# A change to a kernel

A Trainium2 kernel in raw Bass. Each change is traced through the code before it is run; then its result is given, and at the end why.

## The inputs

The reference program's inputs, by name, type and shape:

~~~text
L0_attn_x: float32 [2, 1024, 128]
L0_attn_Wq: float32 [128, 128]
L0_attn_Wk: float32 [128, 128]
L0_attn_Wv: float32 [128, 128]
L0_attn_Wbeta: float32 [128, 32]
L0_attn_bbeta: float32 [32]
L0_attn_Wo: float32 [128, 128]
L0_attn_bo: float32 [128]
L0_attn_ln_gamma: float32 [128]
L0_attn_ln_beta: float32 [128]
L0_ffn_router_w: float32 [8, 128]
L0_ffn_w1: float32 [8, 128, 512]
L0_ffn_w2: float32 [8, 512, 128]
L0_c: float32 [2, 128]
L0_wmod: float32 [128, 768]
~~~

## The kernel

This version passes the check below. Parts that the changes do not touch are left out, as marked.

~~~python
import numpy as np
import concourse.bass as bass
from concourse import mybir
from contextlib import ExitStack
F32 = mybir.dt.float32
BF16 = mybir.dt.bfloat16
U32 = mybir.dt.uint32
ALU = mybir.AluOpType
ACT = mybir.ActivationFunctionType
AX = mybir.AxisListType
P = 128
B, S, DM = 2, 1024, 128
H, DH, C = 16, 8, 2
HC = H * C
ROPE_HALF = DH // 2
NE, FF = 8, 512
TOPK = 2
NTOK = B * S
PAIRS = NTOK * TOPK
CAP = int(1.25 * PAIRS / NE) + 1
LN_EPS = 1e-5
DEN_EPS = 1e-6
TG = 4
GPB = S // (TG * P)
GROUPS = B * GPB
BLK = 32
BPT = P // BLK
SUB = 8
NSUB = BLK // SUB
HG = 4
NHG = H // HG
E1 = DH + 1
HALF = H // 2
SW = HALF * E1
HP = BLK // (C * DH)
PW = HP * E1
NB = TG * BPT
GT = TG * P
RW = DM + 2
CM = CAP - 1
CT = CM // P
ARENA = 24064
ROWS = 12 * 512
CH = (CT + 1) // 2 * P
NHALF = [(0, CH), (CH, CAP - CH)]
FT = FF // P
# ... lines 47 to 53 left out
NCONST = _at
WALL = 3 * DM + HC
ROWV = 3 * DM + HC
def constants():
# ... lines 58 to 82 left out
    tab = lambda f: np.tile(f(ang).astype(np.float32).reshape(S // P, P, ROPE_HALF).transpose(1, 0, 2).reshape(P, -1), (1, B))
# ... lines 84 to 90 left out
OUT_ORDER = list(range(GROUPS))
POOL_OUT = OUT_ORDER[1::4]
VECTOR_OUT = [g for g in OUT_ORDER if g not in POOL_OUT]
class Event:
    def __init__(self, sem, per, ahead):
        self.sem, self.per, self.ahead = sem, per, per if ahead else 0
    def now(self, step, k=None):
        return step * self.per + (self.ahead + (self.per if k is None else k))
    def before(self, step, k=None):
        assert self.ahead
        return step * self.per + (self.per if k is None else k)
class Part:
    def __init__(self, g, step, lo, hi, banks):
        self.g, self.step, self.lo, self.hi = g, step, lo, hi
        self.n = hi - lo
        self.tiles = range(lo, hi)
        self.T_y, self.T_o, self.T_n, self.T_l, self.T_h = banks
        self.stats = 2 * (2 * lo + 1) if lo else 0
def program(nc, x_d, wall_d, wo_d, rows_d, rwt_d, w1_d, w2_d, ct_d, wmod_d, const_d, bo_d, out_d):
    x_v = x_d.rearrange("b (g t p) c -> (b g) p t c", t=TG, p=P)
    out_v = out_d.rearrange("b (g t p) c -> (b g) p t c", t=TG, p=P)
    disp_d = nc.dram_tensor("dispatched", [ROWS, RW], F32, kind="Internal").ap()
    pair_d = nc.dram_tensor("pair_out", [PAIRS, DM], F32, kind="Internal").ap()
    pair_v = pair_d.rearrange("(g t p k) c -> g p t (k c)", t=TG, p=P, k=TOPK)
    def w1_v(e):
        return w1_d[bass.ds(e, 1), :, :].rearrange("e p f -> p (e f)")
    def w2_v(e):
        return w2_d[bass.ds(e, 1), :, :].rearrange("e (f p) h -> p (e f) h", p=P)
    ctx = ExitStack()
    with ctx:
        def sb(name, shape, dt=F32):
            return ctx.enter_context(nc.sbuf_tensor(name, shape, dt))
        def sem(name):
            return ctx.enter_context(nc.semaphore(name))
        ahead_of = {"dve": [], "act": [], "pe": [], "pool": [], "sp": []}
        def event(name, per, ahead=None):
            e = Event(sem(name), per, ahead)
            if ahead:
                ahead_of[ahead].append(e)
            return e
        const = sb("const", [P, NCONST])
        K = {n: const[:, s] for n, s in COL.items()}
# ... lines 133 to 156 left out
        def carver():
            at = [0]
            def carve(*shape):
                n = int(np.prod(shape))
                v = arena[:, at[0]:at[0] + n]
                at[0] += n
                assert at[0] <= ARENA
                names = "abcd"[:len(shape)]
                return v.rearrange(f"p ({' '.join(names)}) -> p {' '.join(names)}", **dict(zip(names, shape)))
            return carve
        carve = carver()
        X = sb("X", [P, GROUPS, TG * DM])
# ... lines 169 to 203 left out
        kT = sb("kT", [P, GT])
# ... lines 205 to 255 left out
        ps = ctx.enter_context(nc.psum_tensor("ps", [P, 8, 512], F32))
# ... lines 257 to 319 left out
        fqx_done = event("fqx_done", 1)
        kT_done = event("kT_done", 1)
        fkT_done = event("fkT_done", 1)
        qiT_done = event("qiT_done", 2)
        sd_group = event("sd_head_groups", NHG * TG, "pe")
# ... lines 325 to 381 left out
        def made(n, a):
            return 2 * (n - 1) + a + 1
        def whole(g):
            return Part(g, g, 0, TG, (T6, T7, T4, T4, T5))
        half_a = Part(GROUPS - 1, GROUPS - 1, 0, TG // 2, (T4, T5, T4, T4, T5))
        half_b = Part(GROUPS - 1, GROUPS, TG // 2, TG, (T6, T7, T6, T6, T7))
        def rope_table(name, g):
            v = K[name].rearrange("p (g t d) -> p g t d", g=GROUPS, t=TG)[:, bass.ds(g, 1), :, :]
            return v.rearrange("p g t d -> p (g t) d").unsqueeze(2).to_broadcast([P, TG, 2 * H, ROPE_HALF])
        def row_bank(u, a):
            return ps[:, 4 + (u * CT + a) % 4, :]
        def output_gate(g):
            return gate_b[:].rearrange("p b g c -> p (b g) c")[:, g:g + 1, :].to_broadcast([P, TG, DM])
        block = ctx.enter_context(nc.Block())
        def apart(eng):
            eng.sem_inc(s_apart, 1)
        def start_ahead(eng, who):
            for e in ahead_of[who]:
                eng.sem_inc(e.sem, e.ahead)
# ... lines 401 to 427 left out
            def slots(e):
                return disp_d[bass.ds(e * CAP, CM), :].rearrange("(p a) c -> p (a c)", a=CT)
# ... lines 430 to 432 left out
            def next_slots(u, i):
                sp.wait_ge(bT_ps[u].sem, bT_ps[u].now(i))
                sp.wait_ge(meta_done[u].sem, meta_done[u].now(i))
                sp.dma_start(xb[:, u, :, :].rearrange("p a c -> p (a c)"), slots(i * 2 + (u + 2))).then_inc(xb_in[u].sem, 16)
            def outs_gone(u, i):
                sp.wait_ge(osc[u].sem, osc[u].now(i))
                sp.sem_inc(outs_left[u].sem, 1)
# ... lines 440 to 467 left out
        def _(pool):
# ... lines 469 to 475 left out
            def inv_std(p, n):
                pool.wait_ge(stats_b.sem, stats_b.now(p.g, p.stats + (n + 1) * (2 * p.n + 1)))
                g_.tensor_tensor(rstd[:, 0, p.lo:p.hi], ve[:, 0, p.lo:p.hi], half_neg[:, 0, p.lo:p.hi], ALU.pow).then_inc(rstd_done.sem, 1)
            def gated_rows(p):
                pool.wait_ge(row_done.sem, row_done.now(p.step, 1))
                g_.tensor_tensor(gh[:, p.lo:p.hi], row[:, p.lo:p.hi, 0, 0:DM], group_table(gate_b, p.g, p.n), ALU.mult).then_inc(gh_done.sem, 1)
# ... lines 482 to 492 left out
            def group_table(v, g, tiles=TG):
                return v[:].rearrange("p b g c -> p (b g) c")[:, bass.ds(g, 1), :].to_broadcast([P, tiles, DM])
            def rows_of(v, g):
                return v[:, bass.ds(g, 1), :].rearrange("p g (t c) -> p (g t) c", c=DM)
            def rope_products(g):
                pool.wait_ge(raw_done.sem, raw_done.now(g))
                uv = raw[:, :, 0:2 * DM].rearrange("p t (h r d) -> p t h r d", r=2, d=ROPE_HALF)
                g_.tensor_tensor(m3[:], uv[:, :, :, 0, :], rope_table("sin", g), ALU.mult).then_inc(rope_b.sem, 1)
                g_.tensor_tensor(m4[:], uv[:, :, :, 1, :], rope_table("cos", g), ALU.mult).then_inc(rope_b.sem, 1)
            def residual_bias(g):
                pool.wait_ge(n1_done.sem, n1_done.now(g))
                pool.wait_ge(s_tables, 3)
                x_ = rows_of(X, g)
                g_.tensor_tensor(x_, x_, group_table(attn_b, g), ALU.add).then_inc(xb_done.sem, 1)
            def query_factors(g):
                pool.wait_ge(ex_done.sem, ex_done.now(g))
                g_.tensor_tensor(fq[:], ex[:, 0:TG * HC].unsqueeze(2).to_broadcast([P, TG * HC, NSUB]),
                                 K["qmask"].unsqueeze(1).to_broadcast([P, TG * HC, NSUB]), ALU.mult).then_inc(fq_done.sem, 1)
            def keys_decayed(g):
                pool.wait_ge(phi_done.sem, phi_done.now(g))
                for t in range(TG):
                    f = ex[:, (2 * TG + t) * HC:(2 * TG + t + 1) * HC].rearrange("p (h c) -> p h c", c=C)
                    g_.tensor_tensor(ks[:, t], phi[:, t, H:2 * H, :].unsqueeze(2).to_broadcast([P, H, C, DH]),
                                     f.unsqueeze(3).to_broadcast([P, H, C, DH]), ALU.mult).then_inc(ks_done.sem, 1)
            def mask_scores(g, t):
                pool.wait_ge(s_copied.sem, s_copied.now(g, t + 1))
                if t >= 2:
                    pool.wait_ge(w_done.sem, w_done.now(g, t - 1))
                else:
                    pool.wait_ge(w_done.sem, w_done.before(g, TG - 1 + t))
                g_.tensor_tensor(s_mk[:, t % 2], s_sb[:, t % 2].rearrange("p a (h t) -> p (a h) t", t=BLK),
                                 K["causal"].unsqueeze(1).to_broadcast([P, H, BLK]), ALU.mult).then_inc(s_masked.sem, 1)
            def mask_states(g, t):
                pool.wait_ge(st_done.sem, st_done.now(g, made(BPT * t + BPT - 1, 1)))
                if t >= 2:
                    pool.wait_ge(att_ps.sem, att_ps.now(g, t - 1))
                else:
                    pool.wait_ge(att_ps.sem, att_ps.before(g, TG - 1 + t))
                pairs = [P, BPT * 2, SW // PW, PW]
                g_.tensor_tensor(sbd[:, t % 2].rearrange("p j a (h w) -> p (j a) h w", w=PW),
                                 state[:, BPT * t:BPT * (t + 1)].rearrange("p j a w -> p (j a) w").unsqueeze(2).to_broadcast(pairs),
                                 K["smask"].rearrange("p (h w) -> p h w", w=PW).unsqueeze(1).to_broadcast(pairs), ALU.mult).then_inc(sbd_done.sem, 1)
            def pool_body(g, more):
                n = g + 1
                mask_scores(g, 2)
                mask_states(g, 2)
                if more:
                    rope_products(n)
                mask_scores(g, 3)
                mask_states(g, 3)
                if more:
                    query_factors(n)
                    residual_bias(n)
                    pool.wait_ge(u_ps.sem, u_ps.now(g))
                    keys_decayed(n)
                if more:
                    inv_std(whole(g), 0)
                    mask_scores(n, 0)
                    inv_std(whole(g), 1)
                    mask_states(n, 0)
                    mask_scores(n, 1)
                    gated_rows(whole(g))
                    mask_states(n, 1)
                    dispatch(whole(g))
                else:
                    inv_std(half_a, 0)
                    inv_std(half_a, 1)
                    inv_std(half_b, 0)
                    inv_std(half_b, 1)
                    dispatch(half_a)
                    dispatch(half_b)
                    gated_rows(half_a)
                    gated_rows(half_b)
            for n, at in enumerate((slice(1, 2), slice(2, GROUPS + 1))):
                pool.wait_ge(stats_a.sem, stats_a.now(0 if n == 0 else GROUPS - 1))
                g_.tensor_tensor(rstd[:, at], ve[:, at], half_neg[:, at], ALU.pow).then_inc(s_rstd, 1)
            pool.wait_ge(s_const, 16)
            rope_products(0)
            query_factors(0)
            keys_decayed(0)
            mask_scores(0, 0)
            mask_states(0, 0)
            mask_scores(0, 1)
            mask_states(0, 1)
            residual_bias(0)
            with pool.Fori(0, GROUPS - 1) as g:
                pool_body(g, True)
            pool_body(GROUPS - 1, False)
            with pool.Fori(0, NE // 2) as i:
                for u in range(2):
                    for a in range(CT):
                        pool.wait_ge(r_done[u].sem, r_done[u].now(i, a + 1))
                        apart(pool)
                        pool.indirect_dma_start(pair_d, bass.IndirectOffsetOnAxis(ap=meta[:, u, a, 0:1].bitcast(U32), axis=0),
                                                orow[:, u, a, :], None, bounds_check=PAIRS - 1, oob_is_err=False).then_inc(osc[u].sem, 16)
            pool.wait_ge(s_lastR, 2)
            pool.indirect_dma_start(pair_d, bass.IndirectOffsetOnAxis(ap=lastx[:, DM:DM + 1].bitcast(U32), axis=0),
                                    lastR[:], None, bounds_check=PAIRS - 1, oob_is_err=False).then_inc(s_lastS, 16)
            for n, g in enumerate(POOL_OUT):
                pool.wait_ge(s_yb[g], 16)
                g_.tensor_tensor(ys[:, g], yb[:, g, :, 0, :], yb[:, g, :, 1, :], ALU.add).then_inc(s_pys, 1)
                pool.wait_ge(s_pys, n + 1)
                g_.tensor_tensor(ys[:, g], ys[:, g], output_gate(g), ALU.mult).then_inc(s_pyg, 1)
                pool.wait_ge(s_pyg, n + 1)
                g_.tensor_tensor(yo[:, g].rearrange("p t c -> p (t c)"), ys[:, g].rearrange("p t c -> p (t c)"), X[:, g], ALU.add).then_inc(s_pyo, 1)
        @block.scalar
        def _(act):
            a_ = nc.scalar
            act.preload_act_table_set("natural_log_exp_and_others")
            start_ahead(act, "act")
            act.wait_ge(s_cs, 1)
            a_.activation(c_e[:], c_s[:], ACT.Exp, scale=-1.0).then_inc(s_ce, 1)
            def layer_input(g):
                act.wait_ge(n1T.sem, n1T.now(g))
                act.wait_ge(s_modc_sb, 3)
                a_.activation(hT[:], T4, ACT.Identity, bias=modc[:, 0, bass.ds(g, 1)], scale=modc[:, 1, bass.ds(g, 1)]).then_inc(hT_done.sem, 1)
            def projections(g):
                for t in range(TG):
                    act.wait_ge(proj.sem, proj.now(g, t + 1))
                    a_.copy(raw[:, t, :], ps[:, 5 - t % 2, 0:WALL]).then_inc(raw_done.sem, 1)
            def softplus(g):
                act.wait_ge(zclamp.sem, zclamp.now(g))
                a_.activation(ze[:], zl[:], ACT.Exp, scale=-1.0).then_inc(zexp.sem, 1)
                act.wait_ge(zexp.sem, zexp.now(g))
                a_.activation(zn[:], ze[:], ACT.Ln, bias=1.0).then_inc(zln.sem, 1)
            def factors(g):
                act.wait_ge(expo_ps.sem, expo_ps.now(g))
                for i in range(NSUB):
                    f = a_.activation(fk[:].rearrange("p t h i -> p (t h) i")[:, :, i], T5[:, i * TG * HC:(i + 1) * TG * HC],
                                      ACT.Exp, bias=K["kbias"][:, i:i + 1])
                f.then_inc(fk_done.sem, 1)
                a_.activation(ex[:], T4[:, 0:3 * TG * HC + TG * 2 * BPT], ACT.Exp, scale=-1.0).then_inc(ex_done.sem, 1)
            def feature_exp(g):
                act.wait_ge(rmin_done.sem, rmin_done.now(g))
                a_.activation(rexp[:], rmin[:], ACT.Exp).then_inc(rexp_done.sem, 1)
            def query_factors_T(g):
                act.wait_ge(tfq.sem, tfq.now(g))
                for j in range(HG):
                    f = a_.mul(fqx[:, :, :, j, :].rearrange("p t b s -> p (t b) s"),
                               T5.rearrange("p (n s) -> p n s", s=BLK), K["hmask"][:, j:j + 1])
                f.then_inc(fqx_done.sem, 1)
            def keys_T(g):
                act.wait_ge(tk.sem, tk.now(g))
                a_.copy(kT[:], T4).then_inc(kT_done.sem, 1)
            def values(g):
                act.wait_ge(s_dms, 1)
                act.wait_ge(raw_done.sem, raw_done.now(g))
                a_.copy(v1[:, :, :, 0:DH], raw[:, :, 2 * DM:3 * DM].rearrange("p t (h d) -> p t h d", d=DH)).then_inc(v1_done.sem, 1)
                act.wait_ge(v1_done.sem, v1_done.now(g))
                for j in range(BPT):
                    a_.mul(vx[:, :, j, :], v1[:].rearrange("p t h e -> p t (h e)"), K["blk"][:, j:j + 1]).then_inc(vx_done.sem, 1)
            def queries_T(g):
                for a, bank in enumerate((T4, T5)):
                    act.wait_ge(tqi.sem, tqi.now(g, a + 1))
                    a_.copy(qiT[:, a, :], bank).then_inc(qiT_done.sem, 1)
            def copy_scores(g, t):
                act.wait_ge(sd_group.sem, sd_group.now(g, NHG * (t + 1)))
                if t >= 2:
                    act.wait_ge(s_masked.sem, s_masked.now(g, t - 1))
                else:
                    act.wait_ge(s_masked.sem, s_masked.before(g, TG - 1 + t))
                a_.copy(s_sb[:, t % 2], S_ps).then_inc(s_copied.sem, 1)
            def output_T(p):
                act.wait_ge(yT_ps.sem, yT_ps.now(p.step))
                a_.copy(yT[:, p.lo * P:p.hi * P], p.T_y[:, p.lo * P:p.hi * P]).then_inc(yT_done.sem, 1)
            def second_input(p):
                act.wait_ge(n2T.sem, n2T.now(p.step))
                at = bass.ds(p.g, 1)
                a_.activation(h2T[:, p.lo * P:p.hi * P], p.T_n[:, p.lo * P:p.hi * P], ACT.Identity, bias=modc[:, 2, at], scale=modc[:, 3, at]).then_inc(h2T_done.sem, 1)
            def pair_rows(p):
                act.wait_ge(h2_ps.sem, h2_ps.now(p.step))
                act.wait_ge(rows_left.sem, rows_left.before(p.g))
                for k in range(TOPK):
                    a_.copy(row[:, p.lo:p.hi, k, 0:DM], p.T_h.rearrange("p (t c) -> p t c", c=DM)[:, p.lo:p.hi]).then_inc(row_done.sem, 1)
            def gap(p):
                act.wait_ge(dl_done.sem, dl_done.now(p.step))
                a_.activation(de[:, p.lo:p.hi], dl[:, p.lo:p.hi], ACT.Exp).then_inc(de_done.sem, 1)
            def act_body(g, more):
                n = g + 1
                act.wait_ge(o_ps.sem, o_ps.before(g))
                act.wait_ge(hT_done.sem, hT_done.now(g))
                a_.activation(h_keep[:], hT[:], ACT.Identity, bias=bo_col[:], scale=1.0).then_inc(keep_done.sem, 1)
                if more:
                    act.wait_ge(keep_done.sem, keep_done.now(g))
                    layer_input(n)
                copy_scores(g, 2)
                if more:
                    projections(n)
                    softplus(n)
                copy_scores(g, 3)
                if more:
                    factors(n)
                    feature_exp(n)
                    query_factors_T(n)
                    keys_T(n)
                    act.wait_ge(att_ps.sem, att_ps.now(g))
                    values(n)
                if more:
                    output_T(whole(g))
                    queries_T(n)
                    copy_scores(n, 0)
                    second_input(whole(g))
                    copy_scores(n, 1)
                    pair_rows(whole(g))
                    gap(whole(g))
                else:
                    output_T(half_a)
                    second_input(half_a)
                    output_T(half_b)
                    pair_rows(half_a)
                    gap(half_a)
                    second_input(half_b)
                    pair_rows(half_b)
                    gap(half_b)
            act.wait_ge(s_bo, 16)
            layer_input(0)
            projections(0)
            softplus(0)
            act.wait_ge(s_const, 16)
            factors(0)
            feature_exp(0)
            query_factors_T(0)
            keys_T(0)
            values(0)
            queries_T(0)
            copy_scores(0, 0)
            copy_scores(0, 1)
            with act.Fori(0, GROUPS - 1) as g:
                act_body(g, True)
            act_body(GROUPS - 1, False)
            act.preload_act_table(ACT.Silu)
            with act.Fori(0, NE // 2) as i:
                for u in range(2):
                    for f in range(FT):
                        for n, (c0, cn) in enumerate(NHALF):
                            k = 2 * f + n
                            act.wait_ge(up_ps[u].sem, up_ps[u].now(i, k + 1))
                            if k == 0:
                                act.wait_ge(r_ps[u].sem, r_ps[u].before(i))
                            a_.activation(hid[:, u, f, c0:c0 + cn], ps[:, k % 4, 0:cn], ACT.Silu).then_inc(hid_done[u].sem, 1)
        @block.vector
        def _(dve):
            v_ = nc.vector
            v_.memset(fill[:], 0.0).then_inc(s_fillms, 1)
            v_.memset(zero[:], 0.0).then_inc(s_fillms, 1)
            dve.wait_ge(s_fillms, 2)
            v_.memset(fill[:, :, DM:DM + 1], 1e9).then_inc(s_fillms, 1)
            v_.memset(v1[:, :, :, DH:E1], 1.0).then_inc(s_dms, 1)
            v_.memset(pre[:], 0.0).then_inc(s_dms, 1)
            start_ahead(dve, "dve")
            dve.wait_ge(s_dms, 2)
            v_.memset(state[:, 0], 0.0).then_inc(s_state0, 1)
            def layernorm(src, at, done, first, lo=0, hi=TG, ready=None):
                for t in range(lo, hi):
                    if ready:
                        dve.wait_ge(*ready(t))
                    v_.bn_stats(st6[:, at, t, :], src[:, t, :]).then_inc(done, 1)
                for t in range(lo, hi):
                    dve.wait_ge(done, first + (t - lo + 1))
                    apart(dve)
                    v_.bn_aggr(mv[:, at, t, :], st6[:, at, t, :]).then_inc(done, 1)
                dve.wait_ge(done, first + 2 * (hi - lo))
                v_.tensor_scalar(ve[:, at, lo:hi], mv[:, at, lo:hi, 1], LN_EPS, None, ALU.add).then_inc(done, 1)
            def rows_of(v, g):
                return v[:, bass.ds(g, 1), :].rearrange("p g (t c) -> p (g t) c", c=DM)
            def statistics(g):
                dve.wait_ge(s_x if g else s_x0, 16)
                layernorm(rows_of(X, g), g + 1, stats_a.sem, g * (2 * TG + 1))
            def normalised(g):
                dve.wait_ge(s_rstd, 1 if isinstance(g, int) else 2)
                at = bass.ds(g + 1, 1)
                for t in range(TG):
                    v_.tensor_scalar(n1[:, t, :], rows_of(X, g)[:, t, :], mv[:, at, t, 0:1].rearrange("p a o -> p (a o)"),
                                     rstd[:, at, t], ALU.subtract, ALU.mult).then_inc(n1_done.sem, 1)
            def decay_logits(g):
                dve.wait_ge(raw_done.sem, raw_done.now(g))
                v_.tensor_tensor(zn[:], raw[:, :, 3 * DM:WALL], vecs[:, 3 * DM:ROWV].unsqueeze(1).to_broadcast([P, TG, HC]), ALU.add).then_inc(zadd.sem, 1)
                dve.wait_ge(zadd.sem, zadd.now(g))
                v_.tensor_scalar(zl[:], zn[:], -30.0, None, ALU.max).then_inc(zclamp.sem, 1)
            def rope_products(g):
                uv = raw[:, :, 0:2 * DM].rearrange("p t (h r d) -> p t h r d", r=2, d=ROPE_HALF)
                v_.tensor_tensor(m1[:], uv[:, :, :, 0, :], rope_table("cos", g), ALU.mult).then_inc(rope_a.sem, 1)
                v_.tensor_tensor(m2[:], uv[:, :, :, 1, :], rope_table("sin", g), ALU.mult).then_inc(rope_a.sem, 1)
            def rates(g):
                dve.wait_ge(zln.sem, zln.now(g))
                v_.tensor_scalar(rate[:], zn[:], float(-np.log(0.999)), float(-np.log(0.001)), ALU.max, ALU.min).then_inc(rate_done.sem, 1)
                dve.wait_ge(rate_done.sem, rate_done.now(g))
            def block_rates(g):
                dve.wait_ge(sum_ps.sem, sum_ps.now(g))
                v_.tensor_tensor(sums[:], T4[:, 448:448 + BPT].unsqueeze(1).to_broadcast([P, TG * 2, BPT]),
                                 K["tile_half"].rearrange("p (a b) -> p a b", b=BPT), ALU.mult).then_inc(sums_done.sem, 1)
# ... lines 784 to 796 left out
                dve.wait_ge(ex_done.sem, ex_done.now(g))
                for t in range(TG):
                    f = ex[:, (TG + t) * HC:(TG + t + 1) * HC].rearrange("p (h c) -> p h c", c=C)
                    v_.tensor_tensor(qi[:, t], phi[:, t, 0:H, :].unsqueeze(2).to_broadcast([P, H, C, DH]),
                                     f.unsqueeze(3).to_broadcast([P, H, C, DH]), ALU.mult).then_inc(qi_done.sem, 1)
            def queries_T(g):
                dve.wait_ge(tq.sem, tq.now(g))
                for j in range(HG):
                    f = v_.tensor_scalar(qx[:, :, :, j, :].rearrange("p t b s -> p (t b) s"),
                                         T4.rearrange("p (n s) -> p n s", s=BLK), K["hmask"][:, j:j + 1], None, ALU.mult)
                f.then_inc(qx_done.sem, 1)
            def factors_T(g):
                dve.wait_ge(tfk.sem, tfk.now(g))
                v_.tensor_copy(fkT[:], T5).then_inc(fkT_done.sem, 1)
            def kept_decays(g):
                dve.wait_ge(ex_done.sem, ex_done.now(g))
                v_.tensor_copy(dec[:], ex[:, 3 * TG * HC:3 * TG * HC + TG * 2 * BPT]).then_inc(dec_done.sem, 1)
            def states(g, t, first=False):
                dve.wait_ge(u_ps.sem, u_ps.now(g, t + 1))
                for j in range(BPT):
                    n = BPT * t + j
                    for a in range(2):
                        if n:
                            dve.wait_ge(st_done.sem, st_done.now(g, made(n, a)))
                        elif first:
                            dve.wait_ge(s_state0, 1)
                            dve.wait_ge(dec_done.sem, dec_done.now(g))
                        else:
                            dve.wait_ge(carry_done.sem, carry_done.now(g - 1))
                            dve.wait_ge(dec_done.sem, dec_done.now(g))
                        if n == NB - 1 and a == 0:
                            dve.wait_ge(sbd_done.sem, sbd_done.now(g, 1))
                        at = (2 * t + a) * BPT + j
                        v_.scalar_tensor_tensor(state[:, (n + 1) % NB, a, :], state[:, n, a, :], dec[:, at:at + 1],
                                                U_ps[:, a, j, :], ALU.mult, ALU.add).then_inc(st_done.sem, 1)
            def gated(g, t):
                dve.wait_ge(sd_group.sem, sd_group.now(g, NHG * (t + 1)))
                dve.wait_ge(s_masked.sem, s_masked.now(g, t + 1))
                if t >= 2:
                    dve.wait_ge(att_ps.sem, att_ps.now(g, t - 1))
                else:
                    dve.wait_ge(att_ps.sem, att_ps.before(g, TG - 1 + t))
                v_.tensor_tensor(wts[:, t % 2].rearrange("p (a h) t -> p a (h t)", a=2), s_mk[:, t % 2].rearrange("p (a h) t -> p a (h t)", a=2),
                                 D_ps, ALU.mult).then_inc(w_done.sem, 1)
            def normed(g, t):
                dve.wait_ge(att_ps.sem, att_ps.now(g, t + 1))
                ov_ = O_ps.rearrange("p (h e) -> p h e", e=E1)
                v_.tensor_scalar(den[:, t, :], ov_[:, :, DH], DEN_EPS, None, ALU.add).then_inc(den_done.sem, 1)
                dve.wait_ge(den_done.sem, den_done.now(g, t + 1))
                v_.reciprocal(rden[:, t, :], den[:, t, :]).then_inc(rden_done.sem, 1)
                dve.wait_ge(rden_done.sem, rden_done.now(g, t + 1))
                v_.tensor_tensor(y[:, t], ov_[:, :, 0:DH], rden[:, t, :].unsqueeze(2).to_broadcast([P, H, DH]), ALU.mult).then_inc(y_done.sem, 1)
            def own_norm(p):
                dve.wait_ge(o_ps.sem, o_ps.now(p.step))
                layernorm(p.T_o.rearrange("p (t c) -> p t c", c=DM), 0, stats_b.sem, stats_b.now(p.g, p.stats), p.lo, p.hi)
                ag = attn_g[:].rearrange("p b g c -> p (b g) c")[:, bass.ds(p.g, 1), :].rearrange("p a c -> p (a c)")
                for t in p.tiles:
                    v_.scalar_tensor_tensor(z3[:, t, :], p.T_o[:, t * P:(t + 1) * P], mv[:, 0, t, 0:1], ag, ALU.subtract, ALU.mult).then_inc(z3_done.sem, 1)
                dve.wait_ge(rstd_done.sem, rstd_done.now(p.step, 1))
                dve.wait_ge(xb_done.sem, xb_done.now(p.g))
                for t in p.tiles:
                    dve.wait_ge(z3_done.sem, z3_done.now(p.g, t + 1))
                    v_.scalar_tensor_tensor(x2[:, t, :], z3[:, t, :], rstd[:, 0, t:t + 1], rows_of(X, p.g)[:, t, :], ALU.mult, ALU.add).then_inc(x2_done.sem, 1)
            def second_statistics(p):
                layernorm(x2, 0, stats_b.sem, stats_b.now(p.g, p.stats + 2 * p.n + 1), p.lo, p.hi,
                          ready=lambda t: (x2_done.sem, x2_done.now(p.g, t + 1)))
            def second_norm(p):
                dve.wait_ge(rstd_done.sem, rstd_done.now(p.step, 2))
                for t in p.tiles:
                    v_.tensor_scalar(n2[:, t, :], x2[:, t, :], mv[:, 0, t, 0:1], rstd[:, 0, t:t + 1], ALU.subtract, ALU.mult).then_inc(n2_done.sem, 1)
            def choice(p):
                at = slice(p.lo, p.hi)
                dve.wait_ge(lg_ps.sem, lg_ps.now(p.step))
                v_.tensor_copy(lg[:, at], p.T_l[:, 0:TG * NE].rearrange("p (t e) -> p t e", e=NE)[:, at]).then_inc(lg_done.sem, 1)
                dve.wait_ge(lg_done.sem, lg_done.now(p.step))
                apart(dve)
                for t in p.tiles:
                    v_.max(mx[:, t, :], lg[:, t, :]).then_inc(mx_done.sem, 1)
                for t in p.tiles:
                    dve.wait_ge(mx_done.sem, mx_done.now(p.g, t + 1))
                    apart(dve)
                    v_.max_index(ix[:, t, :], mx[:, t, :], lg[:, t, :]).then_inc(ix_done.sem, 1)
                v_.tensor_tensor(dl[:, at], mx[:, at, 1], mx[:, at, 0], ALU.subtract).then_inc(dl_done.sem, 1)
                dve.wait_ge(ix_done.sem, ix_done.now(p.g, p.hi))
                v_.tensor_copy(ef[:, at], ix[:, at, 0:TOPK]).then_inc(choice_steps.sem, 1)
                if p.lo == 0:
                    v_.tensor_copy(pre[:, 0, :], pre[:, TG, :]).then_inc(pre_done.sem, 1)
                dve.wait_ge(choice_steps.sem, choice_steps.now(p.step, 1))
                v_.tensor_tensor(oh[:, at], K["iota"].unsqueeze(1).unsqueeze(1).to_broadcast([P, p.n, TOPK, NE]),
                                 ef[:, at].unsqueeze(3).to_broadcast([P, p.n, TOPK, NE]), ALU.is_equal).then_inc(choice_steps.sem, 1)
                dve.wait_ge(choice_steps.sem, choice_steps.now(p.step, 2))
                v_.tensor_tensor(msk[:, at], oh[:, at, 0, :], oh[:, at, 1, :], ALU.add).then_inc(choice_steps.sem, 1)
                dve.wait_ge(choice_steps.sem, choice_steps.now(p.step, 3))
                for t in p.tiles:
                    dve.wait_ge(pre_done.sem, pre_done.now(p.g, t + 1))
                    v_.tensor_tensor(pre[:, t + 1, :], pre[:, t, :], msk[:, t, :], ALU.add).then_inc(pre_done.sem, 1)
            def slot(p):
                at = slice(p.lo, p.hi)
                dve.wait_ge(rk_ps.sem, rk_ps.now(p.step))
                rkv = p.T_l[:, 64:64 + TG * NE].rearrange("p (t e) -> p t e", e=NE)
                for k in range(TOPK):
                    f = v_.tensor_tensor(rm[:, at, k, :], oh[:, at, k, :], rkv[:, at], ALU.mult)
                f.then_inc(slot_steps.sem, 1)
                dve.wait_ge(slot_steps.sem, slot_steps.now(p.step, 1))
                v_.tensor_reduce(rk[:, at], rm[:, at], AX.X, ALU.add).then_inc(slot_steps.sem, 1)
                dve.wait_ge(slot_steps.sem, slot_steps.now(p.step, 2))
                v_.tensor_scalar(ov[:, at], rk[:, at], float(CAP), 1e6, ALU.is_ge, ALU.mult).then_inc(slot_steps.sem, 1)
                v_.scalar_tensor_tensor(sl[:, at], ef[:, at], float(CAP), rk[:, at], ALU.mult, ALU.add).then_inc(slot_steps.sem, 1)
                dve.wait_ge(slot_steps.sem, slot_steps.now(p.step, 4))
                dve.wait_ge(rows_left.sem, rows_left.before(p.g))
                v_.tensor_tensor(idx[:, at], sl[:, at], ov[:, at], ALU.add).then_inc(idx_done.sem, 1)
            def weights(p):
                at = slice(p.lo, p.hi)
                dve.wait_ge(de_done.sem, de_done.now(p.step))
                v_.tensor_scalar(dp[:, at], de[:, at], 1.0, None, ALU.add).then_inc(slot_steps.sem, 1)
                dve.wait_ge(slot_steps.sem, slot_steps.now(p.step, 5))
                v_.reciprocal(w0[:, at], dp[:, at]).then_inc(slot_steps.sem, 1)
                dve.wait_ge(slot_steps.sem, slot_steps.now(p.step, 6))
                v_.tensor_copy(row[:, at, 0, DM + 1], w0[:, at]).then_inc(wrow_done.sem, 1)
                v_.tensor_tensor(row[:, at, 1, DM + 1], w0[:, at], de[:, at], ALU.mult).then_inc(wrow_done.sem, 1)
                v_.tensor_copy(row[:, at, :, DM:DM + 1].bitcast(U32).rearrange("p t k o -> p t (k o)"), pid[:, at]).then_inc(prow_done.sem, 1)
            def residual(p):
                dve.wait_ge(gh_done.sem, gh_done.now(p.step))
                x_ = rows_of(X, p.g)[:, p.lo:p.hi, :]
                v_.tensor_tensor(x_, x2[:, p.lo:p.hi, :], gh[:, p.lo:p.hi, :], ALU.add).then_inc(base_done.sem, 1)
            def dve_body(g, more):
                n = g + 1
                if more:
                    normalised(n)
                normed(g, 0)
                states(g, 2)
                gated(g, 2)
                if more:
                    decay_logits(n)
                    rope_products(n)
                normed(g, 1)
                states(g, 3)
                if more:
                    rates(n)
                    block_rates(n)
                    rotated(n)
                gated(g, 3)
                if more:
                    dve.wait_ge(st_done.sem, st_done.now(g))
                    v_.tensor_scalar(state[:, 0], state[:, 0], K["keep"][:, bass.ds(n, 1)], None, ALU.mult).then_inc(carry_done.sem, 1)
                    features(n)
                    kept_decays(n)
                    normed(g, 2)
                    queries_T(n)
                    factors_T(n)
                    normed(g, 3)
                    own_norm(whole(g))
                    second_statistics(whole(g))
                    gated(n, 0)
                    second_norm(whole(g))
                    states(n, 0)
                    choice(whole(g))
                    states(n, 1)
                    gated(n, 1)
                    slot(whole(g))
                    weights(whole(g))
                    dve.wait_ge(prow_done.sem, prow_done.now(g))
                    v_.tensor_scalar(pid[:], pid[:], float(GT * TOPK), None, ALU.add).then_inc(pid_next.sem, 1)
                    dve.wait_ge(pid_next.sem, pid_next.now(g))
                    residual(whole(g))
                else:
                    own_norm(half_a)
                    normed(g, 2)
                    second_statistics(half_a)
                    second_norm(half_a)
                    normed(g, 3)
                    choice(half_a)
                    own_norm(half_b)
                    slot(half_a)
                    second_statistics(half_b)
                    second_norm(half_b)
                    weights(half_a)
                    choice(half_b)
                    slot(half_b)
                    weights(half_b)
                    residual(half_a)
                    residual(half_b)
            statistics(0)
            normalised(0)
            dve.wait_ge(s_c, 16)
            v_.tensor_scalar(c_s[:], cT[:], -80.0, None, ALU.max).then_inc(s_cs, 1)
            dve.wait_ge(s_ce, 1)
            v_.tensor_scalar(c_s[:], c_e[:], 1.0, None, ALU.add).then_inc(s_cs, 1)
            dve.wait_ge(s_cs, 2)
            v_.reciprocal(c_e[:], c_s[:]).then_inc(s_cs, 1)
            dve.wait_ge(s_cs, 3)
            v_.tensor_tensor(c_silu[:], cT[:], c_e[:], ALU.mult).then_inc(s_csilu, 1)
            dve.wait_ge(s_csilu, 1)
            v_.tensor_copy(c_rep[:], c_silu[:].unsqueeze(2).to_broadcast([P, B, P])).then_inc(s_crep, 1)
            dve.wait_ge(s_vecp, 1)
            v_.tensor_copy(vecs[:], ps[:, 1, 0:ROWV]).then_inc(s_vecs, 1)
            dve.wait_ge(s_modc, 1)
            mc = ps[:, 0, 0:4 * B].rearrange("p (j b) -> p j b", b=B)
            for b in range(B):
                v_.tensor_copy(modc[:, :, b * GPB:(b + 1) * GPB], mc[:, :, b:b + 1].to_broadcast([P, 4, GPB])).then_inc(s_modc_sb, 1)
            dve.wait_ge(s_modc_sb, 2)
            v_.tensor_scalar(modc[:, 1:4:2, :], modc[:, 1:4:2, :], 1.0, None, ALU.add).then_inc(s_modc_sb, 1)
            for g in range(1, GROUPS):
                statistics(g)
            decay_logits(0)
            dve.wait_ge(s_const, 16)
            v_.tensor_copy(tri_b[:], K["tri"]).then_inc(s_trib, 1)
            v_.tensor_copy(pid[:], K["pid"].rearrange("p (t k) -> p t k", k=TOPK)).then_inc(s_trib, 1)
            dve.wait_ge(s_trib, 2)
            rope_products(0)
            rates(0)
            block_rates(0)
            rotated(0)
            dve.wait_ge(s_modb, 1)
            for b in range(B):
                v_.tensor_copy(mod_b[:, b], ps[:, 2 + 4 * b:4 + 4 * b, :].rearrange("p w n -> p (w n)")[:, 0:6 * DM]).then_inc(s_gate, 1)
            features(0)
            kept_decays(0)
            queries_T(0)
            factors_T(0)
            states(0, 0, first=True)
            gated(0, 0)
            states(0, 1)
            gated(0, 1)
            dve.wait_ge(s_gate, 2)
            gv = mod_b[:].rearrange("p b (j c) -> p b j c", c=DM)[:, :, 2:6:3, :]
# ... lines 1023 to 1031 left out
            def per_group(v):
                return v.unsqueeze(2).to_broadcast([P, B, GPB, DM])
# ... lines 1034 to 1040 left out
            def last_slots():
                v_.memset(lastT[:, NE:NE + 1], 0.0).then_inc(s_lastT_sb, 1)
                dve.wait_ge(s_lastT, 1)
                v_.tensor_copy(lastT[:, 0:NE], T4[:, 0:NE]).then_inc(s_lastT_sb, 1)
                dve.wait_ge(s_lastT_sb, 2)
# ... lines 1046 to 1053 left out
            def slot_meta(u, i):
                dve.wait_ge(xb_in[u].sem, xb_in[u].now(i))
                dve.wait_ge(outs_left[u].sem, outs_left[u].before(i))
                v_.tensor_copy(meta[:, u], xb[:, u, :, DM:RW]).then_inc(meta_done[u].sem, 1)
            def rows(u, i, lo, hi):
                if lo == 0:
                    dve.wait_ge(meta_done[u].sem, meta_done[u].now(i))
                    dve.wait_ge(outs_left[u].sem, outs_left[u].before(i))
                for a in range(lo, hi):
                    dve.wait_ge(r_ps[u].sem, r_ps[u].now(i, a + 1))
                    v_.tensor_scalar(orow[:, u, a, :], row_bank(u, a)[:, 0:P], meta[:, u, a, 1:2], None, ALU.mult).then_inc(r_done[u].sem, 1)
# ... lines 1065 to 1071 left out
            def last_out(u, i):
                v_.tensor_copy(lastO[:, bass.ds(i * 2 + u, 1)], row_bank(u, CT - 1)[:, P:P + 1]).then_inc(r_done[u].sem, 1)
# ... lines 1074 to 1098 left out
        def _(pe):
# ... lines 1100 to 1111 left out
            def tr(out, in_, **kw):
                return nc.tensor.transpose(out, in_, ident[0:in_.shape[0], 0:in_.shape[0]])
            def norm_T(g):
                pe.wait_ge(n1_done.sem, n1_done.now(g))
                for t in range(TG):
                    f = tr(T4[:, t * P:(t + 1) * P], n1[:, t, :])
                f.then_inc(n1T.sem, 1)
            def project(g):
                pe.wait_ge(hT_done.sem, hT_done.now(g))
                for t in range(TG):
                    if t >= 2:
                        pe.wait_ge(raw_done.sem, raw_done.now(g, t - 1))
                    mm(ps[:, 5 - t % 2, 0:WALL], hT[:, t * P:(t + 1) * P], wall[:], start=True, stop=True).then_inc(proj.sem, 1)
# ... lines 1125 to 1146 left out
                    f = tr(T5[:, t * P:(t + 1) * P], fqv[:, t, :])
                f.then_inc(tfq.sem, 1)
            def key_T(g):
                pe.wait_ge(qx_done.sem, qx_done.now(g))
                for t in range(TG):
                    f = tr(T4[:, t * P:(t + 1) * P], phi[:, t, H:2 * H, :].rearrange("p h d -> p (h d)"))
                f.then_inc(tk.sem, 1)
                pe.wait_ge(fqx_done.sem, fqx_done.now(g))
                for t in range(TG):
                    f = tr(T5[:, t * P:(t + 1) * P], fk[:, t].rearrange("p h i -> p (h i)"))
                f.then_inc(tfk.sem, 1)
            def decayed_query_T(g):
                pe.wait_ge(qi_done.sem, qi_done.now(g))
                pe.wait_ge(kT_done.sem, kT_done.now(g))
                pe.wait_ge(fkT_done.sem, fkT_done.now(g))
                for a in range(2):
                    for t in range(TG):
                        f = tr(ps[:, 4 + a, t * P:(t + 1) * P], qi[:, t, a * HALF:(a + 1) * HALF].rearrange("p h c d -> p (h c d)"))
                    f.then_inc(tqi.sem, 1)
            def attention(g, t):
                if t == 0:
                    pe.wait_ge(qiT_done.sem, qiT_done.now(g))
                pe.wait_ge(sbd_done.sem, sbd_done.now(g, t + 1))
                pe.wait_ge(y_done.sem, y_done.now(g, t) if t else y_done.before(g))
                for j in range(BPT):
                    for a in range(2):
                        mm(O_ps[j * BLK:(j + 1) * BLK, a * SW:(a + 1) * SW], qiT[:, a, t * P + j * BLK:t * P + (j + 1) * BLK],
                           sbd[:, t % 2, j, a, :], start=(a == 0), stop=False, skip_group_check=True, tile_position=(0, j * BLK))
                pe.wait_ge(w_done.sem, w_done.now(g, t + 1))
                apart(pe)
                for n in range(H):
                    h = ((n % 8) // HG * 2 + n // 8) * HG + n % HG
                    for j in range(BPT):
                        r = slice(j * BLK, (j + 1) * BLK)
                        f = mm(O_ps[r, h * E1:(h + 1) * E1], wts[r, t % 2, n, :], v1[r, t, h, :], start=False, stop=True,
                               skip_group_check=True, tile_position=(j * BLK, j * BLK))
                f.then_inc(att_ps.sem, 1)
            def adds(g, t, first=False):
                if t:
                    pe.wait_ge(st_done.sem, st_done.now(g, 2 * t * BPT))
                else:
                    if not first:
                        pe.wait_ge(z3_done.sem, z3_done.now(g - 1))
                    pe.wait_ge(vx_done.sem, vx_done.now(g))
                    pe.wait_ge(ks_done.sem, ks_done.now(g))
                for a in range(2):
                    for c in range(HALF // HP):
                        h = a * HALF + c * HP
                        f = mm(U_ps[c * 32:(c + 1) * 32, a, :, :], ks[:, t, h:h + HP].rearrange("p h c d -> p (h c d)"),
                               vx[:, t, :, h * E1:h * E1 + PW], start=True, stop=True, tile_position=(0, c * 32))
                f.then_inc(u_ps.sem, 1)
            def scores(g, t):
                pe.wait_ge(s_copied.sem, s_copied.now(g, t) if t else s_copied.before(g))
                pe.wait_ge(w_done.sem, w_done.now(g, t) if t else w_done.before(g))
                apart(pe)
                for hg in range(NHG):
                    if hg >= 2:
                        pe.wait_ge(sd_group.sem, sd_group.now(g, NHG * t + hg - 1))
                        apart(pe)
                    r = slice(hg * 32, hg * 32 + 32)
                    for w, (st, mv_) in enumerate(((kT, qx), (fkT, fqx))):
                        for j in range(BPT):
                            f = mm(ps[j * BLK:(j + 1) * BLK, 2 * (hg % 2) + w, hg // 2 * P:(hg // 2 + 1) * P],
                                   st[r, t * P + j * BLK:t * P + (j + 1) * BLK], mv_[r, t, j].rearrange("p h s -> p (h s)"),
                                   start=True, stop=True, tile_position=(hg * 32, j * BLK))
                    f.then_inc(sd_group.sem, 1)
            def tile_ahead(g, t):
                adds(g, t)
                scores(g, t)
            def output_T(p):
                pe.wait_ge(y_done.sem, y_done.now(p.g, p.hi))
                for t in p.tiles:
                    f = tr(p.T_y[:, t * P:(t + 1) * P], y[:, t].rearrange("p h d -> p (h d)"))
                f.then_inc(yT_ps.sem, 1)
            def input_back(p):
                if p.T_o is T7:
                    pe.wait_ge(st_done.sem, st_done.now(p.g))
                pe.wait_ge(keep_done.sem, keep_done.now(p.g))
                for t in p.tiles:
                    mm(p.T_o[:, t * P:(t + 1) * P], h_keep[:, t * P:(t + 1) * P], ident, start=(t == p.lo), stop=False,
                       skip_group_check=True)
            def out_project(p):
                pe.wait_ge(yT_done.sem, yT_done.now(p.step))
                for t in p.tiles:
                    f = mm(p.T_o[:, t * P:(t + 1) * P], yT[:, t * P:(t + 1) * P], wo[:], start=False, stop=True,
                           skip_group_check=True)
                f.then_inc(o_ps.sem, 1)
            def second_T(p):
                pe.wait_ge(n2_done.sem, n2_done.now(p.g, p.hi))
                for t in p.tiles:
                    f = tr(p.T_n[:, t * P:(t + 1) * P], n2[:, t, :])
                f.then_inc(n2T.sem, 1)
            def route(p):
                pe.wait_ge(h2T_done.sem, h2T_done.now(p.step))
                for t in p.tiles:
                    f = mm(p.T_l[:, t * NE:(t + 1) * NE], h2T[:, t * P:(t + 1) * P], rwt[:], start=True, stop=True)
                f.then_inc(lg_ps.sem, 1)
                for t in p.tiles:
                    f = tr(p.T_h[:, t * P:(t + 1) * P], h2T[:, t * P:(t + 1) * P])
                f.then_inc(h2_ps.sem, 1)
            def ranks(p):
                pe.wait_ge(lg_done.sem, lg_done.now(p.step))
                pe.wait_ge(pre_done.sem, pre_done.now(p.g, p.hi + 1))
                rk_o = p.T_l[:, 64 + p.lo * NE:64 + p.hi * NE]
                mm(rk_o, tri_b[:], msk[:, p.lo:p.hi].rearrange("p t e -> p (t e)"), start=True, stop=False)
                mm(rk_o, ones_b[:], pre[:, p.lo:p.hi, :].rearrange("p t e -> p (t e)"), start=False, stop=True).then_inc(rk_ps.sem, 1)
            def pe_body(g, more):
                n = g + 1
                tile_ahead(g, 2)
                if more:
                    pe.wait_ge(slot_steps.sem, slot_steps.before(g))
                    pe.wait_ge(row_done.sem, row_done.before(g))
                    norm_T(n)
                    project(n)
                attention(g, 1)
                tile_ahead(g, 3)
                if more:
                    exponents(n)
                if more:
                    attention(g, 2)
                    query_T(n)
                    attention(g, 3)
                    key_T(n)
                    input_back(whole(g))
                    output_T(whole(g))
                    out_project(whole(g))
                    decayed_query_T(n)
                    scores(n, 0)
                    adds(n, 0)
                    pe.wait_ge(qiT_done.sem, qiT_done.now(n))
                    scores(n, 1)
                    second_T(whole(g))
                    adds(n, 1)
                    route(whole(g))
                    attention(n, 0)
                    ranks(whole(g))
                else:
                    pe.wait_ge(slot_steps.sem, slot_steps.before(g))
                    pe.wait_ge(row_done.sem, row_done.before(g))
                    input_back(half_a)
                    output_T(half_a)
                    out_project(half_a)
                    attention(g, 2)
                    attention(g, 3)
                    second_T(half_a)
                    input_back(half_b)
                    output_T(half_b)
                    route(half_a)
                    out_project(half_b)
                    ranks(half_a)
                    second_T(half_b)
                    route(half_b)
                    ranks(half_b)
            norm_T(0)
            project(0)
            pe.wait_ge(s_crep, 1)
            for b in range(B):
                mm(ps[:, 2 + 4 * b, :], c_rep[:, b, :], wmod[:, 0:512], start=True, stop=True)
                f = mm(ps[:, 3 + 4 * b, 0:256], c_rep[:, b, :], wmod[:, 512:768], start=True, stop=True)
            f.then_inc(s_modb, 1)
            pe.wait_ge(s_small, 32)
            pe.wait_ge(s_trib, 2)
            exponents(0)
            query_T(0)
            key_T(0)
            decayed_query_T(0)
            pe.wait_ge(s_gate, 2)
            adds(0, 0, first=True)
            scores(0, 0)
            tile_ahead(0, 1)
            attention(0, 0)
            with pe.Fori(0, GROUPS - 1) as g:
                pe_body(g, True)
            pe_body(GROUPS - 1, False)
            def slots_T(u, i):
                pe.wait_ge(xb_in[u].sem, xb_in[u].now(i))
                if u == 0:
                    pe.wait_ge(bT_done[1].sem, bT_done[1].before(i))
                    pe.wait_ge(hid_done[1].sem, hid_done[1].before(i, 2 * FT - 2))
                else:
                    pe.wait_ge(bT_done[0].sem, bT_done[0].now(i))
                    pe.wait_ge(hid_done[0].sem, hid_done[0].now(i, 2 * FT - 2))
                for a in range(CT):
# ... lines 1330 to 1373 left out
_OUT = ((B, S, DM), "float32")
def kernel(**inputs):
# ... lines 1376 to 1393 left out
    args = [nc.dram_tensor(n, v.shape, mybir.dt.from_np(v.dtype), kind="ExternalInput").ap() for n, v in arrays.items()]
    out = nc.dram_tensor("out", _OUT[0], F32, kind="ExternalOutput").ap()
# ... lines 1396 to 1399 left out
~~~

## The check

Each version is built for the chip and then run in the instruction-level simulator with its race detector on. The run must end, and the outputs must be finite and agree with the reference within bounds. A version can fail by a data race, a semaphore race, a deadlock, NaN or inf, wrong values, a read of memory that it has not written, or a refusal by the build. The simulator fills memory that was never written with NaN and refuses most reads of bytes that still belong to an earlier tile. The race detector takes semaphore waits and drains, with what follows from them, as order. Queue order serves between TensorE's matmuls and transposes, except in the row-tile case below; on another engine it does not order a compute instruction's write after an earlier compute instruction's read, whatever the distance. It also counts as data races, when nothing orders them, two engines on one PSUM bank and 32-partition quadrant, reads included; two matmuls from different row tiles of one tiling mode into one bank and quadrant; and two Pool instructions in which different Q7 cores both read or both write the same 16 partitions, the cores being counted from each operand's start partition. A wait on an engine's compute instruction covers its earlier compute instructions. Most reads of SBUF or PSUM bytes last written under another tensor's name are refused, padding included.

## Change 1, to the kernel above

~~~diff
--- before.py
+++ after.py
@@ -546,8 +546,8 @@
                     pool.wait_ge(u_ps.sem, u_ps.now(g))
                     keys_decayed(n)
                 if more:
+                    mask_scores(n, 0)
                     inv_std(whole(g), 0)
-                    mask_scores(n, 0)
                     inv_std(whole(g), 1)
                     mask_states(n, 0)
                     mask_scores(n, 1)
@@ -689,8 +689,8 @@
                     values(n)
                 if more:
                     output_T(whole(g))
+                    copy_scores(n, 0)
                     queries_T(n)
-                    copy_scores(n, 0)
                     second_input(whole(g))
                     copy_scores(n, 1)
                     pair_rows(whole(g))
@@ -846,9 +846,10 @@
                 v_.reciprocal(rden[:, t, :], den[:, t, :]).then_inc(rden_done.sem, 1)
                 dve.wait_ge(rden_done.sem, rden_done.now(g, t + 1))
                 v_.tensor_tensor(y[:, t], ov_[:, :, 0:DH], rden[:, t, :].unsqueeze(2).to_broadcast([P, H, DH]), ALU.mult).then_inc(y_done.sem, 1)
-            def own_norm(p):
+            def own_statistics(p):
                 dve.wait_ge(o_ps.sem, o_ps.now(p.step))
                 layernorm(p.T_o.rearrange("p (t c) -> p t c", c=DM), 0, stats_b.sem, stats_b.now(p.g, p.stats), p.lo, p.hi)
+            def own_norm(p):
                 ag = attn_g[:].rearrange("p b g c -> p (b g) c")[:, bass.ds(p.g, 1), :].rearrange("p a c -> p (a c)")
                 for t in p.tiles:
                     v_.scalar_tensor_tensor(z3[:, t, :], p.T_o[:, t * P:(t + 1) * P], mv[:, 0, t, 0:1], ag, ALU.subtract, ALU.mult).then_inc(z3_done.sem, 1)
@@ -945,9 +946,10 @@
                     queries_T(n)
                     factors_T(n)
                     normed(g, 3)
+                    own_statistics(whole(g))
+                    gated(n, 0)
                     own_norm(whole(g))
                     second_statistics(whole(g))
-                    gated(n, 0)
                     second_norm(whole(g))
                     states(n, 0)
                     choice(whole(g))
@@ -960,12 +962,14 @@
                     dve.wait_ge(pid_next.sem, pid_next.now(g))
                     residual(whole(g))
                 else:
+                    own_statistics(half_a)
                     own_norm(half_a)
                     normed(g, 2)
                     second_statistics(half_a)
                     second_norm(half_a)
                     normed(g, 3)
                     choice(half_a)
+                    own_statistics(half_b)
                     own_norm(half_b)
                     slot(half_a)
                     second_statistics(half_b)
@@ -1196,6 +1200,9 @@
                                vx[:, t, :, h * E1:h * E1 + PW], start=True, stop=True, tile_position=(0, c * 32))
                 f.then_inc(u_ps.sem, 1)
             def scores(g, t):
+                if t == 0:
+                    pe.wait_ge(kT_done.sem, kT_done.now(g))
+                    pe.wait_ge(fkT_done.sem, fkT_done.now(g))
                 pe.wait_ge(s_copied.sem, s_copied.now(g, t) if t else s_copied.before(g))
                 pe.wait_ge(w_done.sem, w_done.now(g, t) if t else w_done.before(g))
                 apart(pe)
@@ -1269,12 +1276,12 @@
                     key_T(n)
                     input_back(whole(g))
                     output_T(whole(g))
+                    scores(n, 0)
                     out_project(whole(g))
                     decayed_query_T(n)
-                    scores(n, 0)
+                    scores(n, 1)
                     adds(n, 0)
                     pe.wait_ge(qiT_done.sem, qiT_done.now(n))
-                    scores(n, 1)
                     second_T(whole(g))
                     adds(n, 1)
                     route(whole(g))
~~~

### Trace

1. The hunks, in order.
   - Pool `pool_body`: `mask_scores(n, 0)` moves ahead of `inv_std(whole(g), 0)` (s_sb, s_mk slot 0, ve, rstd).
   - ACT `act_body`: `copy_scores(n, 0)` moves ahead of `queries_T(n)` (S_ps, s_sb slot 0, T4, T5, qiT).
   - DVE: `own_norm` is split into `own_statistics` and `own_norm`. In the loop `gated(n, 0)` runs between them (D_ps, wts slot 0, st6, mv, ve). The last group calls the pair back to back, for half_a and half_b.
   - PE `scores`: waits on kT_done and fkT_done when t is 0.
   - PE `pe_body`: `scores(n, 0)` goes ahead of `out_project`, and `scores(n, 1)` ahead of `adds(n, 0)` and the qiT_done wait (banks 0 to 3).

2. Pool. `mask_scores(n, 0)` waits for s_copied.now(n, 1) and w_done.before(n, 3). With g=0, n=1 and ahead 4, the latter is 7: three real increments, so `gated(0, 2)`, the last reader of s_mk slot 0, is done. At n=3 it is 15, eleven real ones, the same tile of group 2. Could Pool now block the rstd that DVE needs? That turns on ACT and PE reaching tile 0, taken in step 7.

3. ACT. `copy_scores(n, 0)` waits for sd_group.now(n, 4) and s_masked.before(n, 3), so the earlier read of s_sb slot 0 by `mask_scores(g, 2)` is covered. `queries_T` now reads T4 and T5 later. Who overwrites those banks? `second_T` does, and `pe.wait_ge(qiT_done.sem, qiT_done.now(n))` still stands before it. Nothing between `decayed_query_T(n)` and that wait writes bank 4 or 5: scores use `2 * (hg % 2) + w`, banks 0 to 3, and adds use U_ps.

4. DVE split. `z3` reads `mv[:, 0, t, 0:1]`. Is bn_aggr complete? `layernorm` ends with a wait for first + 2*(hi-lo), then ve; so mv is complete even with `gated` between. Second statistics overwrite mv only after x2_done, which follows z3_done, and ve only after rstd_done.now(p.step, 1). The o_ps wait precedes the T_o reads on the same queue, and `own_norm` inherits it. For half_a and half_b the sequence is as it was, with the same stats_b counts.

5. `gated(n, 0)` early. It waits for sd_group 4, s_masked.now(n, 1) and att_ps.before(n, 3), hence attention(g, 2), the last reader of wts slot 0. Its D_ps read is matched in `scores(n, 1)` by w_done.now(n, 1), and the ACT read by s_copied.now(n, 1). T7 remains occupied by own statistics and z3 meanwhile: `adds(n, 0)` still waits z3_done.now(g) before U_ps is written.

6. PE `scores(n, 0)` early. Operands: qx_done and fqx_done are waited for in `key_T(n)`; kT and fkT were covered by `decayed_query_T`, now later, and the two added waits replace that. Both events have per 1 and no ahead, so the value is n+1; the first call, in the prologue, asks for 1, already met. Banks 0 to 3 are free through s_copied.before(n) and w_done.before(n): all four tiles of group g. Row tiles meet in bank 0 at hg 0 and hg 2, where the wait for sd_group hg-1 orders them, and banks 2 and 3 likewise at hg 3. `scores(n, 0)` falls between `input_back` and `out_project`, while T7 has an open accumulation. Does a start flag clear its bits? The Trainium skill (PSUM page) limits the zero region to the bank written; banks 0 to 3 are not T7's. The transposes before it go to T6.

7. Does a cycle form, with g=0, n=1? DVE does queries_T(1), factors_T(1), normed(0,3). PE `output_T(0)` needs that y_done; `scores(1,0)` needs kT from ACT `keys_T(1)`, already ahead, and fkT. ACT outputs yT, copies tile 0; Pool masks it. PE `out_project(0)` needs only yT; o_ps frees own_statistics, then gated(1,0). `decayed_query_T(1)` needs older results. `scores(1,1)` gets s_copied and w_done. Pool then supplies rstd, DVE z3, and `adds(1,0)` goes. ACT takes queries_T(1), its tqi coming from PE ahead of `scores(1,1)`. No edge points back.

8. Farther on: DVE x2, second statistics, Pool's second inv_std, second_norm, PE second_T. states(1,0) needs adds(1,0); its eighth st_done allows adds(1,1) and mask_states(1,0). Route follows second_input; choice gets lg_ps; states(1,1) has adds(1,1); gated(1,1) gets mask_scores(1,1) after ACT's copy of tile 1. Middle and last loop trips (g=1, 2) shift every value by one step. The tail calls neither moved item for a next group.

9. `features`, `query_T`, `exponents` and `dispatch` are partly left out; their places in the order do not change. S_ps and D_ps definitions are also unseen, but the scores writes fix their banks as 0 to 3.

10. No fault was found. The riskiest new access is the early `scores(n, 0)` read of kT and fkT; it is closed by `pe.wait_ge(kT_done.sem, kT_done.now(g))` and the fkT_done line after it. The early bank reuse is closed by s_copied and w_done. The forecast is a pass.

Verdict before the run: it passes the check (chance of passing: 90 in 100).

### Result

The version passed the check.

## Why change 1 passed

A near version failed with a data race:

~~~text
RaceCondition: Single-core race (core 0)
READ(kT) without proper synchronization with prior op WRITE(kT) which is Activation instruction #49, but this READ is only synchronized with Activation instructions through #48.
Prior Instruction I-675 : ACT TensorCopy wait:S[k_T_ps]>=R[Activation_tmp_604] out=[dt.float32@kT_set:[[512, 128], [1, 512]]] in=[dt.float32@ps_set+2048:[[4096, 128], [1, 512]]]  update:S[kT_done]++1
Current Instruction I-2705 :  PE Matmult out=[dt.float32@ps_set:[[4096, 32], [1, 128]]] in=[dt.float32@arena_set+15232:[[24064, 32], [1, 128]], dt.float32@kT_set:[[512, 32], [1, 32]]] start_tensor_calc=True stop_tensor_calc=True tile_size=(32, 32) tile_position=(0, 0) 
~~~

From that version to this one:

~~~diff
--- before.py
+++ after.py
@@ -1201,4 +1201,7 @@
                 f.then_inc(u_ps.sem, 1)
             def scores(g, t):
+                if t == 0:
+                    pe.wait_ge(kT_done.sem, kT_done.now(g))
+                    pe.wait_ge(fkT_done.sem, fkT_done.now(g))
                 pe.wait_ge(s_copied.sem, s_copied.now(g, t) if t else s_copied.before(g))
                 pe.wait_ge(w_done.sem, w_done.now(g, t) if t else w_done.before(g))
@@ -1277,7 +1280,7 @@
                     out_project(whole(g))
                     decayed_query_T(n)
+                    scores(n, 1)
                     adds(n, 0)
                     pe.wait_ge(qiT_done.sem, qiT_done.now(n))
-                    scores(n, 1)
                     second_T(whole(g))
                     adds(n, 1)
~~~

The riskiest move is `scores(n, 0)` placed ahead of `decayed_query_T(n)`. In the kernel before the change, that function's waits on `kT_done` and `fkT_done` stood ahead of every scores matmul, so they covered the reads of `kT` and `fkT`. After the move they come too late. The passing version puts `pe.wait_ge(kT_done.sem, kT_done.now(g))` and the `fkT_done` line at the head of `scores` for t 0.

The near version lacks those lines. Its message names ACT #49, the copy into `kT` with `update:S[kT_done]++1`, against a PE matmul reading `kT` at `tile_position=(0, 0)`. PE was ordered only through ACT #48, likely the last `a_.mul` of `query_factors_T`, which `key_T` awaits through `fqx_done` and which directly precedes `keys_T` on ACT. The deciding rule comes from the message: a read must be synchronized through the instruction that wrote the bytes. `fkT`, written by DVE, had no such gap: `output_T(whole(g))`, ahead of `scores(n, 0)` on PE, waits for `y_done` of `normed(g, 3)`, which DVE issues after `factors_T(n)`, and a wait on an engine's compute instruction covers its earlier compute instructions.

Bank reuse stays covered by `s_copied.before(g)` and `w_done.before(g)`, and `adds(n, 0)` still waits for `z3_done.now(g - 1)`.

On a chip. No chip run of this version is shown, and a pass in the simulator leaves that open.

The trace in hindsight. The forecast was right. Step 6 decided it: it saw that the waits in `decayed_query_T` now come later and that the two new lines replace them, as the near run confirms for `kT`. It did not see that `output_T`'s `y_done` wait already covers `fkT`.

Step 3 is false in "Who overwrites those banks? `second_T` does": for `whole(g)` it writes only T4, while T5 is overwritten by the `p.T_h` transposes of `route`, which also come after the qiT_done wait. Step 8 is false in "its eighth st_done allows adds(1,1) and mask_states(1,0)": eight is right for `adds`, but `mask_states` needs `made(3, 1)`, which is 6.

The pass settles, for the simulator, step 7's question of a cycle. Step 9 named the left-out lines. Increment counts for `w_done` and `att_ps` also rested on unprinted declarations.

To carry over. When a consumer on one engine's queue is moved ahead of a function that held the waits for its operands, list those waits and check that each operand's producer is still awaited before the first moved read.
